# A change to a kernel

A Trainium2 kernel in raw Bass. Each change is traced through the code before it is run; then its result is given, and at the end why.

## The inputs

From the reference program:

~~~python
kernel_name = 'mk_adj_resnorm_d4_adj_r2_917f06'
~~~

The reference program's inputs, by name, type and shape:

~~~text
x: float32 [2048, 64]
adj: float32 [2048, 2048]
L0_gnn_W: float32 [128, 64]
L0_gnn_b: float32 [64]
L1_gnn_t: float32 [1]
L1_gnn_B: float32 [64, 64]
L1_gnn_W1: float32 [65, 128]
L1_gnn_b1: float32 [128]
L1_gnn_W2: float32 [128, 64]
L1_gnn_b2: float32 [64]
L2_gnn_weight: float32 [64, 64]
L2_gnn_bias: float32 [64]
L3_gnn_kernel: float32 [64, 64]
L3_gnn_bias: float32 [64]
~~~

## The kernel

This version passes the check below. Parts that the changes do not touch are left out, as marked.

~~~python
from contextlib import ExitStack
import numpy as np
import concourse.bass as bass
from concourse import mybir
ALU = mybir.AluOpType
ACT = mybir.ActivationFunctionType
AX_X = mybir.AxisListType.X
F32 = mybir.dt.float32
F16 = mybir.dt.float16
BF16 = mybir.dt.bfloat16
I32 = mybir.dt.int32
I16 = mybir.dt.int16
U16 = mybir.dt.uint16
RMAX = bass.bass_isa.ReduceOp.max
P = 128
QD = 32
NQ = P // QD
CW = 512
# ... lines 19 to 30 left out
def gnn_kernel(nc, x, adj, wpack, cpack, out):
    N, D = x.shape
    NB = N // P
    NE = N // CW
    NR = NB // NE
# ... lines 36 to 39 left out
    CR, CTOT = column_ranges(CCOLS)
    PART_SCALE = [None, 4096.0, 4096.0, 16384.0]
    SUM_SCALE = [None, 1 / 4096.0, 2.0 ** (127 - NEIGHBOURS) / 4096.0, 1 / 16384.0]
    with ExitStack() as ctx:
# ... lines 44 to 47 left out
        def sem(name):
            return ctx.enter_context(nc.semaphore(name))
        stage = sb("stage", [P, SLOTS, NQ, QROWS], F32)
        AT = sb("AT", [P, NB, NE, CW], BF16)
        WT = sb("WT", [P, NE, NB, CW], I16)
        XP = sb("XP", [P, 2, NB, 2 * D], F16)
        X = sb("X", [P, NB, D], F32)
        Z = sb("Z", [P, NB, D], F32)
        XB = sb("XB", [P, NB, D], F32)
        weights = sb("weights", [P, WTOT], F32)
        cb = sb("cb", [P, CTOT], BF16)
# ... lines 59 to 66 left out
        root = sb("root", [P, NE, 2, NR], F32)
        power = sb("power", [P, 2, NB], F32)
        wmean = sb("wmean", [P, len(CENTRED)], F32)
        xmean = sb("xmean", [P, NB], F32)
# ... lines 71 to 86 left out
        xs = sb("xs", [P, 8], F32)
        xt0 = diag[:].rearrange("p c n -> p (c n)").bitcast(F32).rearrange("p (k n) -> p k n", k=2)
        sumL, xtL, hid = stage[:, 0], stage[:, 2], stage[:, 3]
        psS = [psum(f"psS{i}", [P, CW], F32) for i in range(2)]
        psC = [psum(f"psC{i}", [P, CW], F32) for i in range(2)]
        psN = [psum(f"psN{i}", [P, CW], F32) for i in range(2)]
        psX = psum("psX", [P, CW], F32)
        psH = psum("psH", [P, CW], F32)
        x_loaded = sem("x_loaded")
        consts_loaded = sem("consts_loaded")
        own_weights_loaded = sem("own_weights_loaded")
        weights_loaded = sem("weights_loaded")
        filled = [sem(f"filled{i}") for i in range(ALL_SLOTS)]
        transposed = sem("transposed")
        h_bias_ready = sem("h_bias_ready")
# ... lines 102 to 107 stand in the diff
        counts_taken = sem("counts_taken")
        deg_ready = sem("deg_ready")
        deg_taken = sem("deg_taken")
# ... lines 111 to 113 left out
        sum_ready = sem("sum_ready")
# ... lines 115 to 119 left out
        z_ready = sem("z_ready")
        z_taken = sem("z_taken")
# ... lines 122 to 128 left out
        root_ready = sem("root_ready")
        x_ready = sem("x_ready")
# ... lines 131 to 135 left out
        n2_ready = sem("n2_ready")
        nroot_ready = sem("nroot_ready")
        atanh_in = sem("atanh_in")
# ... lines 139 to 145 stand in the diff
        def W(name, upto=None):
            return weights[:, WR[name][0]:WR[upto or name][1]]
        def C(name):
            return cb[:, CR[name][0]:CR[name][1]]
        def chunk(e, n=1):
            return slice(NR * e, NR * (e + n))
        def layer_chunk(l, e):
            return NE * l + e
        def parts_count(l, e):
            return 1 if l == 0 else 2 + layer_chunk(l - 1, e)
        def per_node(row):
            return row.unsqueeze(2).to_broadcast([P, row.shape[1], D])
        def per_feature(row, n=NR):
            return row.unsqueeze(1).to_broadcast([P, n, D])
        def natural(cols):
# ... lines 161 to 171 stand in the diff
            return sum(slot_of(k) == slot_of(m) for k in range(m))
        def slot(s):
            if s < SLOTS:
                return stage[:, s]
            flat = WT[:, s // 2].rearrange("p k n -> p (k n)").bitcast(F32)
            return flat[:, (s % 2) * N:(s % 2 + 1) * N].rearrange("p (Q j) -> p Q j", Q=NQ)
        CHAIN = NB // 2
        def chain_block(bank, k):
            return (NB - 1 if bank == 0 else CHAIN - 1) - k
# ... lines 181 to 186 stand in the diff
            def load_lower(m):
                if m >= ALL_SLOTS:
                    sp.wait_ge(transposed, m - 8 + 1 if m < 12 else m - 6 + 1)
                for q in range(NQ // 2):
                    sp.dma_start(slot(slot_of(m))[QD * q:QD * (q + 1)], ad[m, q]
# ... lines 192 to 220 stand in the diff
                pool.wait_ge(ss_ready, e + 1)
                nc.gpsimd.tensor_tensor(ssroot[:, chunk(e)], ss[:, chunk(e)], power[:, 0, 0:NR],
                                        ALU.pow).then_inc(ssroot_ready, 1)
            def var_root(l, e):
                pool.wait_ge(var_ready, layer_chunk(l, e) + 1)
                n = 2 if l == 2 else 1
                nc.gpsimd.tensor_tensor(root[:, e, 0:n], var[:, e, 0:n], power[:, 0:n, 0:NR],
                                        ALU.pow).then_inc(root_ready, 1)
            def diagonals(e):
                pool.wait_ge(deg_taken, e + 1)
                nc.gpsimd.tensor_tensor(diag[:, chunk(e)], C("paired").unsqueeze(1).to_broadcast([P, NR, P]),
                                        ndeg[:, chunk(e)].unsqueeze(2).to_broadcast([P, NR, P]), ALU.mult
                                        ).then_inc(diag_ready, 1)
            def residual(l, e):
                pool.wait_ge(x_ready, layer_chunk(l - 1, e) + 1)
                if l == 1 and e == 0:
                    pool.wait_ge(centred, 1)
                nc.gpsimd.tensor_tensor(XB[:, chunk(e)], X[:, chunk(e)], per_feature(W(f"b{l}")),
                                        ALU.add).then_inc(xb_ready, 1)
            def norm_root(h):
                pool.wait_ge(n2_ready, h + 1)
                cs = chunk(2 * h, 2)
                nc.gpsimd.tensor_tensor(nroot[:, cs], n2[:, cs], power[:, 1, 0:2 * NR], ALU.pow
                                        ).then_inc(nroot_ready, 1)
            nc.gpsimd.memset(power[:, 0], -0.5)
            nc.gpsimd.memset(v[:, :, D:D + 1], LN_EPS)
            nc.gpsimd.memset(power[:, 1], 0.5).then_inc(power_ready, 1)
# ... lines 248 to 275 stand in the diff
                var_root(3, e)
        @block.scalar
        def _(act):
            def load_upper(m):
                if m >= ALL_SLOTS:
                    act.wait_ge(transposed, m - 8 + 1 if m < 12 else m - 6 + 1)
# ... lines 282 to 287 stand in the diff
                    act.wait_ge(scale_ready, 1)
                if l == 0 and e >= 2:
                    act.wait_ge(z_ready, e - 1)
                to = xt0[:, e % 2] if l == 0 else xtL[:, e]
                scale = xs[:, 3:4] if l == 0 else SUM_SCALE[1]
                nc.scalar.activation(to, psX[:], ACT.Copy, scale=scale).then_inc(xt_taken, 1)
            def take_counts(e):
                act.wait_ge(counts_ready, e + 1)
                if e >= 2:
                    act.wait_ge(chain_ready, NB * (e - 2) + 2)
                nc.scalar.activation(cnt[:, e % 2].rearrange("p r (k h) b -> p (r k) h b", h=2), natural(psH[:]),
                                     ACT.Copy).then_inc(counts_taken, 1)
            def take_sum(l, e):
                i = layer_chunk(l, e)
                act.wait_ge(sum_ready, i + 1)
# ... lines 303 to 305 left out
                scale = xs[:, 3:4] if l == 0 else SUM_SCALE[l]
                nc.scalar.activation(to.rearrange("p (k h b) -> p k h b", h=2, b=QD), natural(sum_bank(l, e)[:]),
                                     ACT.Copy, scale=scale).then_inc(sum_taken, 1)
# ... lines 309 to 313 left out
            def take_hidden(e):
# ... lines 315 to 317 left out
                nc.scalar.activation(hid[:, e], psX[:], ACT.Tanh, bias=W("h_bias")).then_inc(hid_taken, 1)
            def squares(l, e):
                act.wait_ge(dense_taken, layer_chunk(l, e) + 1)
                nc.scalar.activation(v[:, chunk(e), 0:D], t[:, chunk(e)], ACT.Square, scale=0.125
                                     ).then_inc(square_ready, 1)
            def norm_tanh(e):
                act.wait_ge(norm_ready, e + 1)
                nc.scalar.activation(tanh[:, chunk(e)], norm[:, chunk(e)], ACT.Tanh).then_inc(tanh_ready, 1)
            def norm_squares(e):
                act.wait_ge(dense_ready, layer_chunk(3, e) + 1)
                rows = dense_bank(3, e)[:].rearrange("p (r f) -> p r f", r=NR)[:, :, D:2 * D]
                nc.scalar.activation(v[:, chunk(e), 0:D], rows, ACT.Square).then_inc(sq_ready, 1)
            def project(e):
                act.wait_ge(gain_ready, e // 2 + 1)
                rows = dense_bank(3, e)[:].rearrange("p (r f) -> p r f", r=NR)[:, :, 0:D]
                for r in range(NR):
# ... lines 334 to 345 stand in the diff
                nc.scalar.activation(logs[:, 0, cs], norm[:, cs], ACT.Ln, bias=1.0, scale=1.0)
# ... lines 347 to 372 stand in the diff
                    take_xt(1, 1)
                    take_hidden(1)
            for n in range(CHAIN_IN_SUMS[3], CHAIN_LOOP):
                take_chain(n)
            take_sum(1, 0)
            take_xt(1, 2)
            take_sum(1, 1)
# ... lines 380 to 386 stand in the diff
            take_hidden(3)
            take_sum(1, 3)
            squares(1, 2)
            squares(1, 3)
            take_sum(2, 0)
            take_sum(2, 1)
            squares(2, 0)
            take_sum(2, 2)
            squares(2, 1)
# ... lines 396 to 403 stand in the diff
            take_sum(3, 1)
            norm_squares(0)
# ... lines 406 to 413 left out
            take_logs(1)
            squares(3, 0)
# ... lines 416 to 425 stand in the diff
            def step(ins):
                steps[0] += 1
                ins.then_inc(dve_step, 1)
                dve.wait_ge(dve_step, steps[0])
            def transposes(m):
                e, r = m // NR, m % NR
                dve.wait_ge(filled[slot_of(m)], 16 * NQ * (fills_before(m) + 1))
                halves = slot(slot_of(m)).rearrange("p Q j -> p (Q j)").bitcast(BF16).rearrange(
                    "p (k h c a w) -> p k h c a w", k=2, h=2, a=QD, w=2)
                to = AT[:, :, e, P * r:P * (r + 1)].rearrange("p c (k b h) -> p k c b h", k=2, h=2)
                nc.vector.transpose(to[:, :, :, :, 0], halves[:, :, 0, :, :, 1])
                nc.vector.transpose(to[:, :, :, :, 1], halves[:, :, 1, :, :, 1]).then_inc(transposed, 1)
            def split(l, e, rows, scale):
                parts = XP[:, l % 2, chunk(e)]
# ... lines 440 to 449 stand in the diff
                step(nc.vector.tensor_scalar(degp[:, cs], psH[:, cs], 1.0, 1.0, ALU.add, ALU.max))
                step(nc.vector.scalar_tensor_tensor(floor[:, cs], degp[:, cs], 1e-24, degp[:, cs], ALU.mult, ALU.mult))
                nc.vector.tensor_scalar(ndeg[:, cs], psH[:, cs], -1.0, None, ALU.mult).then_inc(deg_taken, 1)
            def activate0(e):
                rows = psN[0][:, 0:NR * D].rearrange("p (r f) -> p r f", r=NR)
                dve.wait_ge(dz_ready, e + 1)
                dve.wait_ge(dense_ready, e + 1)
                nc.vector.tensor_tensor(t[:, chunk(e)], rows, Z[:, chunk(e)], ALU.add).then_inc(dense_taken, 1)
                dve.wait_ge(dense_taken, e + 1)
                step(nc.vector.tensor_scalar(y[:], t[:, chunk(e)], 0.0, None, ALU.max))
                step(nc.vector.tensor_tensor(u[:], y[:], y[:], ALU.mult))
                step(nc.vector.tensor_reduce(ss[:, chunk(e)], u[:], AX_X, ALU.add))
                nc.vector.tensor_tensor(ss[:, chunk(e)], ss[:, chunk(e)], floor[:, chunk(e)], ALU.max
                                        ).then_inc(ss_ready, 1)
                step(nc.vector.tensor_reduce(ymean[:], y[:], AX_X, ALU.add))
                step(nc.vector.scalar_tensor_tensor(y[:], per_node(ymean[:]), -1.0 / D, y[:], ALU.mult, ALU.add))
            def combine0(e):
                te = t[:, chunk(e)]
                dve.wait_ge(ssroot_ready, e + 1)
                step(nc.vector.tensor_tensor(te, y[:], per_node(ssroot[:, chunk(e)]), ALU.mult))
                step(nc.vector.tensor_tensor(te, te, XB[:, chunk(e)], ALU.add))
                step(nc.vector.tensor_tensor(u[:], te, te, ALU.mult))
                step(nc.vector.tensor_reduce(var[:, e, 1], u[:], AX_X, ALU.add))
                nc.vector.tensor_scalar(var[:, e, 0], var[:, e, 1], 1.0 / D, LN_EPS, ALU.mult, ALU.add
                                        ).then_inc(var_ready, 1)
            def variance(l, e):
                i = layer_chunk(l, e)
                dve.wait_ge(square_ready, i - NE + 1)
                if l == 2:
                    step(nc.vector.tensor_reduce(var[:, e, 1], v[:, chunk(e), 0:D], AX_X, ALU.add))
                    nc.vector.tensor_scalar(var[:, e, 0], var[:, e, 1], LN_EPS, None, ALU.add).then_inc(var_ready, 1)
                else:
                    nc.vector.tensor_reduce(var[:, e, 0], v[:, chunk(e)], AX_X, ALU.add).then_inc(var_ready, 1)
            def normalise(l, e):
                i = layer_chunk(l, e)
# ... lines 485 to 492 stand in the diff
                rows = dense_bank(l, e)[:, 0:NR * D].rearrange("p (r f) -> p r f", r=NR)
# ... lines 494 to 500 stand in the diff
                nc.vector.tensor_scalar(norm[:, cs], norm[:, cs], 8.0, 10.0, ALU.mult, ALU.min).then_inc(norm_ready, 1)
                dve.wait_ge(norm_ready, e + 1)
# ... lines 503 to 513 stand in the diff
                dve.wait_ge(sq_ready, 2 * h + 2)
                nc.vector.tensor_reduce(n2[:, cs], v[:, cs, 0:D], AX_X, ALU.add).then_inc(n2_ready, 1)
                dve.wait_ge(n2_ready, h + 1)
                step(nc.vector.tensor_scalar(n2c[:, cs], n2[:, cs], 1.0, None, ALU.min))
                step(nc.vector.tensor_scalar(p, n2c[:, cs], 1.0 / 13, None, ALU.mult))
                for odd in (11, 9, 7, 5, 3):
                    step(nc.vector.scalar_tensor_tensor(p, p, 1.0 / odd, n2c[:, cs], ALU.add, ALU.mult))
                step(nc.vector.tensor_scalar(g, n2c[:, cs], 0.0625, None, ALU.is_ge))
            def log_in(h):
                cs = chunk(2 * h, 2)
                n, p, q = norm[:, cs], series[:, cs], inv[:, cs]
                dve.wait_ge(nroot_ready, h + 1)
                nc.vector.tensor_scalar(n, nroot[:, cs], 0.999, None, ALU.min).then_inc(atanh_in, 1)
# ... lines 527 to 530 left out
            def log_map(h):
                cs = chunk(2 * h, 2)
                p, g, q, w = series[:, cs], large[:, cs], inv[:, cs], gain[:, cs]
                dve.wait_ge(ln_ready, h + 1)
                step(nc.vector.tensor_tensor(w, logs[:, 0, cs], logs[:, 1, cs], ALU.subtract))
                step(nc.vector.scalar_tensor_tensor(w, w, 0.5, p, ALU.mult, ALU.subtract))
                step(nc.vector.tensor_tensor(w, w, g, ALU.mult))
                step(nc.vector.tensor_tensor(w, w, p, ALU.add))
                nc.vector.tensor_tensor(w, w, q, ALU.mult).then_inc(gain_ready, 1)
            def add_projected(e):
# ... lines 541 to 543 left out
                nc.vector.tensor_tensor(t[:, chunk(e)], t[:, chunk(e)], XB[:, chunk(e)], ALU.add
                                        ).then_inc(dense_taken, 1)
            dve.wait_ge(x_loaded, 16 * NQ)
# ... lines 547 to 594 stand in the diff
            normalise(1, 0)
            variance(1, 1)
            add_residual(1, 2)
            normalise(1, 1)
            variance(1, 2)
            add_residual(1, 3)
            normalise(1, 2)
            variance(1, 3)
            normalise(1, 3)
# ... lines 604 to 618 stand in the diff
            norm_in(1)
            log_in(1)
# ... lines 621 to 624 left out
            variance(3, 1)
            add_projected(2)
# ... lines 627 to 634 stand in the diff
                bank = sum_bank(l, e)[:]
                if c % NR == 0:
                    pe.wait_ge(parts_ready, parts_count(l, c // NR))
                if c == 0:
                    if l == 0 and e >= 1:
                        pe.wait_ge(sum_taken, e)
                    if l == 1 and e == 1:
                        pe.wait_ge(z_taken, NE)
                    if l == 1 and e == 2:
                        pe.wait_ge(sum_taken, NE)
                    if l == 1 and e == 3:
                        pe.wait_ge(chain_taken, CHAIN_ALL)
                    if l >= 2:
                        pe.wait_ge(sum_taken, layer_chunk(l - 1, e) + 1)
                if l == 2 and c == 0:
                    pe.wait_ge(chain_taken, NB * (e + 1))
                matrix = WT[:, e, c].bitcast(BF16) if l == 2 else AT[:, c, e]
                last = c == NB - 1 and l >= 2
                ins = nc.tensor.matmul(bank, XP[:, l % 2, c], matrix, start=(c == 0), stop=last)
                if last:
                    ins.then_inc(sum_ready, 1)
            def sums(l, e, groups):
                for g in groups:
                    for c in range(NR * g, NR * (g + 1)):
                        sum_block(l, e, c)
            def add_own(l, e):
                if l == 1:
                    pe.wait_ge(diag_ready, e + 1)
                for r in range(NR):
                    c = NR * e + r
                    ins = nc.tensor.matmul(sum_bank(l, e)[:, P * r:P * (r + 1)], XP[:, l % 2, c],
                                           diag[:, c] if l == 1 else C("paired"), start=False, stop=(r == NR - 1))
                ins.then_inc(sum_ready, 1)
            def transpose_x(l, e):
                j = NE * l + e
                if j >= 1:
                    pe.wait_ge(xt_taken, j)
                if l == 1 and e >= 1:
                    pe.wait_ge(hid_taken, e)
                pe.wait_ge(parts_ready, parts_count(l, e))
                for r in range(NR):
                    ins = nc.tensor.matmul(psX[:, P * r:P * (r + 1)], XP[:, l % 2, NR * e + r], C("ident"),
                                           start=True, stop=True)
                ins.then_inc(xt_ready, 1)
            def own_part(e):
# ... lines 680 to 689 stand in the diff
                if e >= 1:
                    pe.wait_ge(deg_taken, e)
                for k in range(NR):
                    for g in range(NQ):
# ... lines 694 to 699 stand in the diff
                    c = NR * e + r
                    ins = nc.tensor.matmul(psH[:, c:c + 1], cnt[:, e % 2, r].rearrange("p Q b -> p (Q b)"),
                                           C("each"), start=True, stop=True)
                ins.then_inc(deg_ready, 1)
# ... lines 704 to 709 stand in the diff
                    nc.tensor.matmul(acc, C(f"begin{bank}"), cnt[:, e % 2].rearrange("p r (k h) b -> p (r k) b h", h=2),
                                     start=True, stop=False)
                else:
                    nc.tensor.matmul(acc, C("past"), AT[:, c + 1, e], start=False, stop=False,
                                     skip_group_check=True)
                nc.tensor.matmul(acc, C("own"), AT[:, c, e], start=False, stop=True,
                                 skip_group_check=(k > 0)).then_inc(chain_ready, 1)
            def hidden(e):
# ... lines 718 to 720 left out
                nc.tensor.matmul(psX[:], W("W1"), xtL[:, e], start=True, stop=True).then_inc(hid_ready, 1)
            def dense(l, e):
                i = layer_chunk(l, e)
                bank = dense_bank(l, e)
                pe.wait_ge(sum_taken, i + 1)
                if l == 0:
                    pe.wait_ge(dense_taken, e) if e else pe.wait_ge(z_taken, NE)
# ... lines 728 to 746 left out
                for r in range(NR):
                    cols = slice(P * r, P * (r + 1))
                    to = bank[:, D * r:D * (r + 1)]
                    if l == 0:
                        ins = nc.tensor.matmul(to, sum0[:, e % 2, cols], W("WB"), start=True, stop=True)
                    if l == 1:
                        nc.tensor.matmul(to, hid[:, e, cols], W("W2"), start=True, stop=False)
                        ins = nc.tensor.matmul(to, sumL[:, e, cols], W("BT"), start=False, stop=True)
                    if l == 2:
                        ins = nc.tensor.matmul(to, sumL[:, e, cols], W("WL2"), start=True, stop=True)
                    if l == 3:
                        ins = nc.tensor.matmul(bank[:, 2 * D * r:2 * D * (r + 1)], sumL[:, e, cols], W("K", "I"),
                                               start=True, stop=True)
                ins.then_inc(dense_ready, 1)
            every = range(NE)
# ... lines 762 to 792 stand in the diff
            counts(e)
            sums(0, e, range(0, 2))
            degrees(e)
            sums(0, e, range(2, 4))
            add_own(0, e)
            for n in range(CHAIN_IN_SUMS[e], CHAIN_LOOP):
                chain(n)
                k = n - CHAIN_IN_SUMS[e] - 2
# ... lines 801 to 809 stand in the diff
            sums(1, 1, late)
            add_own(1, 1)
            dense(1, 0)
            hidden(2)
            for n in range(CHAIN_LOOP, CHAIN_ALL):
                chain(n)
                k = 2 * (n - CHAIN_LOOP)
                if k < 12:
                    sum_block(1, 2, k)
                    sum_block(1, 2, k + 1)
            dense(1, 1)
            transpose_x(1, 3)
            sums(1, 2, late)
            add_own(1, 2)
# ... lines 824 to 854 left out
def packed_weights(inputs):
# ... lines 856 to 861 left out
    cols = {
# ... lines 863 to 870 left out
def packed_constants():
    j1, j = np.meshgrid(np.arange(P), np.arange(P), indexing="ij")
    same = j1 // QD == j // QD
    step, top = float(P), float(P * NEIGHBOURS)
# ... lines 875 to 878 left out
    paired = j1 == (j // (2 * QD) * 2 + j % 2) * QD + j % (2 * QD) // 2
    count = 1.0 * (np.arange(P)[:, None] // QD == np.arange(QD)[None, :])
    cols = {"ident": np.eye(P), "paired": 1.0 * paired, "own": own, "past": block - own,
# ... lines 882 to 901 left out
~~~

## The check

Each version is built for the chip and then run in the instruction-level simulator with its race detector on. The run must end, and the outputs must be finite and agree with the reference within bounds. A version can fail by a data race, a semaphore race, a deadlock, NaN or inf, wrong values, a read of memory that it has not written, or a refusal by the build. The simulator fills memory that was never written with NaN and refuses most reads of bytes that still belong to an earlier tile.

## Change 1, to the kernel above

~~~diff
--- before.py
+++ after.py
@@ -102,6 +102,9 @@
         xmax_ready = sem("xmax_ready")
         xmax_all = sem("xmax_all")
         scale_ready = sem("scale_ready")
+        inverse_ready = sem("inverse_ready")
+        high_ready = sem("high_ready")
+        z_biased = sem("z_biased")
         pool_step = sem("pool_step")
         parts_ready = sem("parts_ready")
         counts_ready = sem("counts_ready")
@@ -139,7 +142,6 @@
         ln_ready = sem("ln_ready")
         gain_ready = sem("gain_ready")
         projected = sem("projected")
-        x_rescaled = sem("x_rescaled")
         power_ready = sem("power_ready")
         centred = sem("centred")
         stored = sem("stored")
@@ -161,11 +163,17 @@
             return cols.rearrange("p (k b h) -> p k h b", b=QD, h=2)
         def sum_bank(l, e):
             return psS[0] if l == 0 else (psS[1], psN[1], psS[0], psC[0])[e]
+        def z_bank(e):
+            return (psN[0], psN[1], psS[1], psC[0])[e]
         def dense_bank(l, e):
             return psN[0] if l == 0 else (psN[0], psH)[e % 2] if l == 1 else (psN[0], psH, psX, psC[1])[e]
-        CHAIN_IN_SUMS = (0, 11, 27, 42)
-        CHAIN_LOOP = 56
+        CHAIN_IN_SUMS = (0, 6, 23, 40)
+        CHAIN_LOOP = 50
         CHAIN_ALL = NB * NE
+        def chain_in_sums(e):
+            return range(CHAIN_IN_SUMS[e], min(CHAIN_IN_SUMS[e] + NB // 2, NB * e))
+        def chain_after_sums(e):
+            return range(chain_in_sums(e).stop, CHAIN_IN_SUMS[e + 1])
         def slot_of(m):
             return m if m < 8 else m - 8 if m < 12 else m - 6 if m < 14 else m - 14
         def fills_before(m):
@@ -181,6 +189,9 @@
         xd = x.rearrange("(q c b) f -> q b c f", q=NQ, b=QD)
         ad = adj.rearrange("(Q c b) (q j) -> c q b Q j", Q=NQ, c=NB, q=NQ)
         od = out.rearrange("(q c b) f -> q b c f", q=NQ, b=QD)
+        def store(queue, h, q):
+            cs = chunk(2 * h, 2)
+            queue.dma_start(od[q][:, cs], X[QD * q:QD * (q + 1), cs]).then_inc(stored, 16)
         block = ctx.enter_context(nc.Block())
         @block.sync
         def _(sp):
@@ -192,29 +203,31 @@
                                  ).then_inc(filled[slot_of(m)], 16)
             for q in range(NQ // 2):
                 sp.dma_start(X[QD * q:QD * (q + 1)], xd[q]).then_inc(x_loaded, 16)
-            sp.dma_start(cb[:].bitcast(U16), cpack).then_inc(consts_loaded, 16)
             first = WR["WB"][0]
             load_lower(0)
+            sp.dma_start(cb[:].bitcast(U16), cpack).then_inc(consts_loaded, 16)
             sp.dma_start(weights[:, 0:first], wpack[:, 0:first]).then_inc(own_weights_loaded, 16)
             for m in range(1, NR):
                 load_lower(m)
             sp.dma_start(weights[:, first:WTOT], wpack[:, first:WTOT]).then_inc(weights_loaded, 16)
             for m in range(NR, NB):
                 load_lower(m)
-            for e in range(NE):
-                if e < 2:
-                    sp.wait_ge(x_rescaled, e + 1)
-                else:
-                    sp.wait_ge(x_ready, layer_chunk(3, e - 2) + 1)
-                for q in range(NQ):
-                    sp.dma_start(od[q][:, chunk(e)], X[QD * q:QD * (q + 1), chunk(e)]).then_inc(stored, 16)
-            sp.wait_ge(stored, 16 * NE * NQ)
+            sp.wait_ge(x_ready, layer_chunk(3, 1) + 1)
+            for q in range(NQ):
+                store(sp, 0, q)
+            sp.wait_ge(x_ready, layer_chunk(3, 3) + 1)
+            for q in range(NQ // 2):
+                store(sp, 1, q)
+            sp.wait_ge(stored, 16 * 2 * NQ)
         @block.gpsimd
         def _(pool):
+            def add_bias(e):
+                pool.wait_ge(z_taken, e + 1)
+                nc.gpsimd.tensor_tensor(Z[:, chunk(e)], Z[:, chunk(e)], per_feature(W("b0")), ALU.add
+                                        ).then_inc(z_biased, 1)
             def weigh(e):
                 pool.wait_ge(deg_taken, e + 1)
-                if e == 0:
-                    pool.wait_ge(z_taken, NE)
+                pool.wait_ge(z_biased, e + 1)
                 nc.gpsimd.tensor_tensor(Z[:, chunk(e)], Z[:, chunk(e)], per_node(degp[:, chunk(e)]),
                                         ALU.mult).then_inc(dz_ready, 1)
             def l2_root(e):
@@ -248,28 +261,35 @@
             pool.wait_ge(power_ready, 1)
             pool.wait_ge(xmax_ready, 1)
             nc.gpsimd.partition_all_reduce(xs[:, 1:2], xs[:, 0:1], P, RMAX).then_inc(xmax_all, 1)
+            pool.wait_ge(own_weights_loaded, 16)
+            for e in range(NE):
+                add_bias(e)
             pool.wait_ge(consts_loaded, 16)
-            for e in range(NE - 1):
+            for e in range(NE - 2):
                 weigh(e)
-                if e >= 1:
-                    residual(1, e - 1)
                 l2_root(e)
                 var_root(0, e)
                 diagonals(e)
-            weigh(NE - 1)
-            residual(1, NE - 2)
-            l2_root(NE - 1)
-            diagonals(NE - 1)
-            var_root(0, NE - 1)
-            residual(1, NE - 1)
+            e = NE - 2
+            weigh(e)
+            l2_root(e)
+            weigh(e + 1)
+            residual(1, 0)
+            var_root(0, e)
+            diagonals(e)
+            residual(1, 1)
+            l2_root(e + 1)
+            diagonals(e + 1)
+            residual(1, 2)
+            var_root(0, e + 1)
+            residual(1, 3)
             for e in range(NE):
                 var_root(1, e)
                 residual(2, e)
-            var_root(2, 0)
-            for e in range(1, NE):
+            for e in range(NE):
                 var_root(2, e)
-                residual(3, e - 1)
-            residual(3, NE - 1)
+            for e in range(NE):
+                residual(3, e)
             for h in range(2):
                 norm_root(h)
             for e in range(NE):
@@ -282,6 +302,13 @@
                 for q in range(NQ // 2, NQ):
                     act.dma_start(slot(slot_of(m))[QD * q:QD * (q + 1)], ad[m, q]
                                   ).then_inc(filled[slot_of(m)], 16)
+            def split_high():
+                act.wait_ge(inverse_ready, 1)
+                nc.scalar.activation(XP[:, 0, :, 0:D], X[:], ACT.Copy, scale=xs[:, 4:5]).then_inc(high_ready, 1)
+            def take_z(e):
+                act.wait_ge(z_ready, e + 1)
+                nc.scalar.activation(Z[:, chunk(e)], z_bank(e)[:, 0:NR * D].rearrange("p (r f) -> p r f", r=NR),
+                                     ACT.Copy).then_inc(z_taken, 1)
             def take_xt(l, e):
                 act.wait_ge(xt_ready, NE * l + e + 1)
                 if l == 0 and e == 0:
@@ -334,12 +361,6 @@
                     c = NR * e + r
                     ins = nc.scalar.activation(t[:, c], rows[:, r], ACT.Copy, scale=gain[:, c:c + 1])
                 ins.then_inc(projected, 1)
-            def rescale(e):
-                act.wait_ge(root_ready, layer_chunk(3, e) + 1)
-                for r in range(NR):
-                    c = NR * e + r
-                    ins = nc.scalar.activation(X[:, c], t[:, c], ACT.Copy, scale=root[:, e, 0, r:r + 1])
-                ins.then_inc(x_rescaled, 1)
             def take_logs(h):
                 act.wait_ge(atanh_in, h + 1)
                 cs = chunk(2 * h, 2)
@@ -347,26 +368,41 @@
                 nc.scalar.activation(logs[:, 1, cs], norm[:, cs], ACT.Ln, bias=1.0, scale=-1.0).then_inc(ln_ready, 1)
             for q in range(NQ // 2, NQ):
                 act.dma_start(X[QD * q:QD * (q + 1)], xd[q]).then_inc(x_loaded, 16)
-            for m in range(NR):
+            for m in range(NR + 1):
                 load_upper(m)
-            for e in range(NE):
-                take_xt(0, e)
-                load_upper(NR + e)
+            split_high()
+            take_xt(0, 0)
+            load_upper(5)
+            take_xt(0, 1)
+            load_upper(6)
+            take_z(0)
+            take_xt(0, 2)
+            load_upper(7)
+            take_z(1)
+            take_xt(0, 3)
+            load_upper(8)
+            take_z(2)
+            load_upper(9)
+            take_z(3)
+            load_upper(10)
+            load_upper(11)
             for e in range(NE):
                 take_counts(e)
                 if e >= 1 and e < 3:
-                    for n in range(CHAIN_IN_SUMS[e], NB * e):
+                    for n in chain_in_sums(e):
                         take_chain(n)
+                        if n == CHAIN_IN_SUMS[1] + 5:
+                            load_upper(14)
                 take_sum(0, e)
                 if e < 3:
-                    for n in range(NB * e, CHAIN_IN_SUMS[e + 1]):
+                    for n in chain_after_sums(e):
                         take_chain(n)
-                        if e == 0 and n < 4:
-                            load_upper(8 + n)
-                        if e == 1 and n < NB + 2:
-                            load_upper(n - NB + 12)
-                        if e == 1 and n >= NB + 4 and n < NB + 6:
-                            load_upper(n - NB + 10)
+                        if n == 1:
+                            load_upper(12)
+                        if n == CHAIN_IN_SUMS[1] - 1:
+                            load_upper(13)
+                        if n == NB + 1:
+                            load_upper(15)
                 if e == 2:
                     take_xt(1, 0)
                     take_hidden(0)
@@ -380,7 +416,8 @@
             take_hidden(2)
             for n in range(CHAIN_LOOP, CHAIN_ALL):
                 take_chain(n)
-            squares(1, 0)
+                if n == CHAIN_LOOP + 1:
+                    squares(1, 0)
             take_xt(1, 3)
             take_sum(1, 2)
             squares(1, 1)
@@ -396,8 +433,8 @@
             take_sum(2, 3)
             norm_tanh(0)
             squares(2, 2)
+            squares(2, 3)
             norm_tanh(1)
-            squares(2, 3)
             norm_tanh(2)
             norm_tanh(3)
             take_sum(3, 0)
@@ -416,10 +453,11 @@
             squares(3, 1)
             project(2)
             project(3)
-            rescale(0)
-            rescale(1)
             squares(3, 2)
             squares(3, 3)
+            act.wait_ge(x_ready, layer_chunk(3, 3) + 1)
+            for q in range(NQ // 2, NQ):
+                store(act, 1, q)
         @block.vector
         def _(dve):
             steps = [0]
@@ -440,10 +478,6 @@
                 step(nc.vector.tensor_scalar(parts[:, :, 0:D], rows, scale, None, ALU.mult))
                 nc.vector.scalar_tensor_tensor(parts[:, :, D:2 * D], rows, scale, parts[:, :, 0:D],
                                                ALU.mult, ALU.subtract).then_inc(parts_ready, 1)
-            def take_z(e):
-                dve.wait_ge(z_ready, e + 1)
-                rows = psN[e % 2][:, 0:NR * D].rearrange("p (r f) -> p r f", r=NR)
-                nc.vector.tensor_tensor(Z[:, chunk(e)], rows, per_feature(W("b0")), ALU.add).then_inc(z_taken, 1)
             def take_degrees(e):
                 cs = chunk(e)
                 dve.wait_ge(deg_ready, e + 1)
@@ -485,8 +519,8 @@
                 dve.wait_ge(root_ready, i + 1)
                 nc.vector.tensor_tensor(X[:, chunk(e)], t[:, chunk(e)], per_node(root[:, e, 0]), ALU.mult
                                         ).then_inc(x_ready, 1)
-                dve.wait_ge(x_ready, i + 1 if l < 3 else i - 1)
                 if l < 2:
+                    dve.wait_ge(x_ready, i + 1)
                     split(l + 1, e, X[:, chunk(e)], PART_SCALE[l + 1])
             def add_residual(l, e):
                 i = layer_chunk(l, e)
@@ -494,7 +528,7 @@
                 dve.wait_ge(xb_ready, i - NE + 1)
                 dve.wait_ge(dense_ready, i + 1)
                 nc.vector.tensor_tensor(t[:, chunk(e)], rows, XB[:, chunk(e)], ALU.add).then_inc(dense_taken, 1)
-            def exp_map(e):
+            def exp_gain(e):
                 cs = chunk(e)
                 dve.wait_ge(root_ready, layer_chunk(2, e) + 1)
                 step(nc.vector.tensor_tensor(norm[:, cs], root[:, e, 0], root[:, e, 1], ALU.mult))
@@ -503,11 +537,12 @@
                 step(nc.vector.tensor_scalar(gain[:, cs], norm[:, cs], 1e-8, None, ALU.add))
                 step(nc.vector.reciprocal(gain[:, cs], gain[:, cs]))
                 step(nc.vector.tensor_tensor(gain[:, cs], gain[:, cs], root[:, e, 0], ALU.mult))
+            def exp_map(e):
+                cs = chunk(e)
                 dve.wait_ge(tanh_ready, e + 1)
                 step(nc.vector.tensor_tensor(gain[:, cs], gain[:, cs], tanh[:, cs], ALU.mult))
                 step(nc.vector.tensor_tensor(u[:], t[:, cs], per_node(gain[:, cs]), ALU.mult))
                 split(3, e, u[:], PART_SCALE[3])
-                normalise(2, e)
             def norm_in(h):
                 cs = chunk(2 * h, 2)
                 p, g = series[:, cs], large[:, cs]
@@ -547,48 +582,53 @@
             nc.vector.tensor_reduce(xs[:, 0:1], X[:].rearrange("p c f -> p (c f)"), AX_X, ALU.max,
                                     apply_absolute_value=True).then_inc(xmax_ready, 1)
             step(nc.vector.tensor_reduce(xmean[:], X[:], AX_X, ALU.add))
+            transposes(0)
             dve.wait_ge(xmax_all, 1)
             step(nc.vector.tensor_scalar(xs[:, 2:3].bitcast(I32), xs[:, 1:2].bitcast(I32), 0x7F800000, None,
                                          ALU.bitwise_and))
             step(nc.vector.tensor_scalar(xs[:, 2:3], xs[:, 2:3], 2.0 ** -100, 2.0 ** 100, ALU.max, ALU.min))
             nc.vector.tensor_scalar(xs[:, 3:4], xs[:, 2:3], 2.0 ** -14, None, ALU.mult).then_inc(scale_ready, 1)
             dve.wait_ge(scale_ready, 1)
-            step(nc.vector.reciprocal(xs[:, 4:5], xs[:, 3:4]))
-            step(nc.vector.tensor_scalar(XP[:, 0, :, 0:D], X[:], xs[:, 4:5], None, ALU.mult))
+            nc.vector.reciprocal(xs[:, 4:5], xs[:, 3:4]).then_inc(inverse_ready, 1)
+            nc.vector.scalar_tensor_tensor(XB[:], per_node(xmean[:]), -1.0 / D, X[:], ALU.mult, ALU.add)
+            dve.wait_ge(high_ready, 1)
+            dve.wait_ge(inverse_ready, 1)
             nc.vector.scalar_tensor_tensor(XP[:, 0, :, D:2 * D], X[:], xs[:, 4:5], XP[:, 0, :, 0:D],
                                            ALU.mult, ALU.subtract).then_inc(parts_ready, 1)
-            transposes(0)
-            nc.vector.scalar_tensor_tensor(XB[:], per_node(xmean[:]), -1.0 / D, X[:], ALU.mult, ALU.add)
-            transposes(1)
-            dve.wait_ge(own_weights_loaded, 16)
-            take_z(0)
-            transposes(2)
-            take_z(1)
-            take_z(2)
-            transposes(3)
-            take_z(3)
+            for m in range(1, 7):
+                transposes(m)
             dve.wait_ge(weights_loaded, 16)
             nc.vector.scalar_tensor_tensor(W("h_bias"), W("w1t"), W("t"), W("h_bias"), ALU.mult, ALU.add
                                            ).then_inc(h_bias_ready, 1)
+            take_degrees(0)
+            transposes(7)
+            activate0(0)
+            transposes(8)
+            combine0(0)
+            transposes(9)
+            normalise(0, 0)
+            take_degrees(1)
+            transposes(10)
+            transposes(11)
+            activate0(1)
+            transposes(12)
+            combine0(1)
+            transposes(13)
+            normalise(0, 1)
+            take_degrees(2)
+            transposes(14)
+            transposes(15)
+            activate0(2)
             bundle = W(CENTRED[0], CENTRED[-1]).rearrange("p (k f) -> p k f", f=D)
             step(nc.vector.tensor_reduce(wmean[:], bundle, AX_X, ALU.add))
             nc.vector.scalar_tensor_tensor(bundle, wmean[:].unsqueeze(2).to_broadcast([P, len(CENTRED), D]), -1.0 / D,
                                            bundle, ALU.mult, ALU.add).then_inc(centred, 1)
-            for e in range(NE - 1):
-                transposes(NR * e + 4)
-                if e >= 1:
-                    normalise(0, e - 1)
-                take_degrees(e)
-                transposes(NR * e + 5)
-                transposes(NR * e + 6)
-                activate0(e)
-                transposes(NR * e + 7)
-                combine0(e)
-            normalise(0, NE - 2)
-            take_degrees(NE - 1)
-            activate0(NE - 1)
-            combine0(NE - 1)
-            normalise(0, NE - 1)
+            take_degrees(3)
+            combine0(2)
+            activate0(3)
+            normalise(0, 2)
+            combine0(3)
+            normalise(0, 3)
             add_residual(1, 0)
             variance(1, 0)
             add_residual(1, 1)
@@ -604,15 +644,21 @@
             add_residual(2, 0)
             variance(2, 0)
             add_residual(2, 1)
+            exp_gain(0)
             variance(2, 1)
             exp_map(0)
             add_residual(2, 2)
+            add_residual(2, 3)
+            exp_gain(1)
             variance(2, 2)
             exp_map(1)
-            add_residual(2, 3)
             variance(2, 3)
+            exp_gain(2)
             exp_map(2)
+            exp_gain(3)
             exp_map(3)
+            for e in range(NE):
+                normalise(2, e)
             norm_in(0)
             log_in(0)
             log_map(0)
@@ -627,8 +673,8 @@
             add_projected(3)
             variance(3, 2)
             variance(3, 3)
-            normalise(3, 2)
-            normalise(3, 3)
+            for e in range(NE):
+                normalise(3, e)
         @block.tensor
         def _(pe):
             def sum_block(l, e, c):
@@ -680,10 +726,8 @@
                 pe.wait_ge(xt_taken, e + 1)
                 if e == 0:
                     pe.wait_ge(own_weights_loaded, 16)
-                if e >= 2:
-                    pe.wait_ge(z_taken, e - 1)
                 for r in range(NR):
-                    ins = nc.tensor.matmul(psN[e % 2][:, D * r:D * (r + 1)], xt0[:, e % 2, P * r:P * (r + 1)], W("WA"),
+                    ins = nc.tensor.matmul(z_bank(e)[:, D * r:D * (r + 1)], xt0[:, e % 2, P * r:P * (r + 1)], W("WA"),
                                            start=True, stop=True)
                 ins.then_inc(z_ready, 1)
             def counts(e):
@@ -694,6 +738,24 @@
                         ins = nc.tensor.matmul(psH[QD * g:QD * (g + 1)], C("count"), AT[:, NQ * g + k, e],
                                                start=(k == 0), stop=(k == NR - 1))
                 ins.then_inc(counts_ready, 1)
+            def first_half(h):
+                cols = slice(2 * P * h, 2 * P * (h + 1))
+                pe.wait_ge(transposed, 2 * h + 2)
+                for k in range(NR):
+                    for g in range(NQ):
+                        ins = nc.tensor.matmul(psH[QD * g:QD * (g + 1), cols], C("count"), AT[:, NQ * g + k, 0, cols],
+                                               start=(k == 0), stop=(k == NR - 1))
+                if h == 1:
+                    ins.then_inc(counts_ready, 1)
+                for c in range(NB):
+                    nc.tensor.matmul(psS[0][:, cols], XP[:, 0, c], AT[:, c, 0, cols], start=(c == 0), stop=False)
+                    if h == 1 and c == NB // 2 - 1:
+                        degrees(0)
+                for r in range(2 * h, 2 * h + 2):
+                    ins = nc.tensor.matmul(psS[0][:, P * r:P * (r + 1)], XP[:, 0, r], C("paired"), start=False,
+                                           stop=(r % 2 == 1))
+                if h == 1:
+                    ins.then_inc(sum_ready, 1)
             def degrees(e):
                 pe.wait_ge(counts_taken, e + 1)
                 for r in range(NR):
@@ -704,6 +766,8 @@
             def chain(n):
                 e, k, bank = n // NB, n % NB // 2, n % 2
                 acc, c = psC[bank][:], chain_block(bank, k)
+                if n == 0:
+                    pe.wait_ge(z_taken, NE)
                 if n >= 2:
                     pe.wait_ge(chain_taken, n - 1)
                 if k == 0:
@@ -762,31 +826,36 @@
             late = range(NE - 1, NE)
             pe.wait_ge(consts_loaded, 16)
             transpose_x(0, 0)
-            for e in every:
-                if e + 1 < NE:
-                    transpose_x(0, e + 1)
-                own_part(e)
+            transpose_x(0, 1)
+            own_part(0)
+            transpose_x(0, 2)
+            own_part(1)
+            first_half(0)
+            transpose_x(0, 3)
+            own_part(2)
+            own_part(3)
+            first_half(1)
             for e in range(NE - 1):
-                pe.wait_ge(transposed, NR * (e + 1))
-                counts(e)
-                for c in range(NB):
-                    sum_block(0, e, c)
-                    if c == NB // 2 - 1:
-                        degrees(e)
-                    n = CHAIN_IN_SUMS[e] + c // 2
-                    if c % 2 == 1 and n < NB * e:
-                        chain(n)
-                add_own(0, e)
-                for n in range(NB * e, CHAIN_IN_SUMS[e + 1]):
+                if e >= 1:
+                    pe.wait_ge(transposed, NR * (e + 1))
+                    counts(e)
+                    for c in range(NB):
+                        sum_block(0, e, c)
+                        if c == NB // 2 - 1:
+                            degrees(e)
+                        if c % 2 == 1 and c // 2 < len(chain_in_sums(e)):
+                            chain(chain_in_sums(e)[c // 2])
+                    add_own(0, e)
+                for k, n in enumerate(chain_after_sums(e)):
                     chain(n)
-                    if n % NB == 1:
+                    if k == 1:
                         dense(0, e)
+                    if e == 2 and 2 <= k < 6:
+                        sum_block(1, 0, k - 2)
+                        sum_block(1, 1, k - 2)
             transpose_x(1, 0)
-            sums(1, 0, range(0, 1))
             hidden(0)
-            sums(1, 1, range(0, 1))
             transpose_x(1, 1)
-            sums(1, 0, range(1, 2))
             hidden(1)
             e = NE - 1
             pe.wait_ge(transposed, NB)
@@ -801,9 +870,8 @@
                 if k == -1:
                     dense(0, e)
                 if 0 <= k < 8:
+                    sum_block(1, 0, NR + k)
                     sum_block(1, 1, NR + k)
-                if 8 <= k < 12:
-                    sum_block(1, 0, k)
             sums(1, 0, late)
             add_own(1, 0)
             transpose_x(1, 2)
~~~

### Trace

**1. Hunks, in order.** NB=16, NE=4, NR=4.
- Semaphores: `inverse_ready`, `high_ready` and `z_biased` added, `x_rescaled` removed.
- `z_bank` = psN0, psN1, psS1, psC0. `CHAIN_IN_SUMS` = (0,6,23,40), `CHAIN_LOOP` = 50, plus range helpers.
- `store` writes half of X for one q. SP moves the `cb` load and issues six stores; ACT issues two.
- Pool: `add_bias`; `weigh` waits `z_biased`; roots and residuals reordered.
- ACT: `split_high`, `take_z`, new load positions, `rescale` gone, `squares`/`norm_tanh` reordered.
- DVE: `take_z` gone, `normalise` wait narrowed, `exp_gain` split from `exp_map`, order changed in start-up, layer 0 and layer 2, all `normalise(3, e)` on DVE.
- PE: `own_part` banks, `first_half`, chain wait on `z_taken`, loops rewritten.

**2. Chain ranges.** In sums: e=0 is empty, e=1 is 6..13, e=2 is 23..30. After sums: 0..5, 14..22, 31..39. Then 40..49 and 50..63. ACT and PE use the same ranges, so n runs 0..63 once on each. Chain 16 follows `counts(1)`, 32 follows `counts(2)`, 48 follows `counts(3)`.

**3. Start-up.** DVE: `transposes(0)` needs `filled[0]` = 64, which the unblocked first loads give. `inverse_ready` lets ACT write XP's high half; DVE waits `high_ready` and `inverse_ready`, then increments `parts_ready`. PE sees ACT's bytes through DVE. X was loaded before `inverse_ready`, so ACT's read is ordered. The scale is a [P,1] fp32 operand, legal for ACT. The low part is computed from the stored high part, so ACT's rounding is compensated.

**4. PE against ACT on psX and xt0.** PE: transpose 0, 1, own 0, transpose 2, own 1, `first_half(0)`, transpose 3, own 2, own 3. ACT: xt 0, xt 1, z 0, xt 2, z 1, xt 3, z 2, z 3. `take_xt(0,2)` wants `z_ready` 1, from own 0, which wants `xt_taken` 1 and `own_weights_loaded`. `take_xt(0,3)` wants `z_ready` 2 and transpose 3, which follows `transposed` 2; DVE reaches that with loads 0 and 1. No cycle.

**5. Do the new z banks collide?** psS1 next serves `sum_block(1, 0, ...)`, which has no wait of its own on `z_taken`. It stands behind `chain(0)`, and `if n == 0: pe.wait_ge(z_taken, NE)` covers psC0 and psS1 too. psN0 is covered by `dense(0,0)`, psN1 by `sum_block(1,1,0)`.

**6. `first_half`.** h=0 reads AT columns 0..255 after `transposed` 2; h=1 reads 256..511 after 4. Does the second `start` harm the first half's sums? The Trainium skill's PSUM page says it clears bits across the bank and quadrants, not data. First-half counts and sums, including both `paired` products, are complete, so their data stays. `degrees(0)` overwrites psH columns 0..3 only after `counts_taken` 1. The single `sum_ready` increment is at h=1.

**7. xt0 aliases `diag`.** `diagonals(0)` comes after Pool's `add_bias(3)`, which waits `z_taken` 4, hence after all `own_part` reads. Closed by `pool.wait_ge(z_taken, e + 1)`.

**8. Z.** ACT writes, Pool adds b0, waits `z_biased`, multiplies, and DVE waits `dz_ready`. b0 lies in the own-weights load that Pool waits for.

**9. Loads.** Load 12 wants `transposed` 7 (`transposes(6)`, early). Load 13 at n=5 wants 8, after `take_degrees(0)`, which `first_half(1)` feeds. Load 14 at n=11 wants 9; DVE needs `dense(0,0)` for that, issued at k=1 before e=1. Load 15 at n=17 wants 10. The `filled` semaphores are never refilled before their wait. xtL and hid are slots 2 and 3, last read by m=10 and 11; PE waited `transposed` 12 before `transpose_x(1,0)`.

**10. DVE, Pool and PE in layer 0.** e=1: `take_degrees(1)` needs PE's `counts(1)`: `transposed` 8 and `deg_taken` 1, both earlier. e=2 needs `transposed` 12; m=10 and 11 precede `activate0(1)`. `sum_block(1,0,0)` at k=2 needs `parts_ready` 2, from `normalise(0,0)`. `transpose_x(1,1)` needs 3, from `normalise(0,1)`, before `take_degrees(2)`. PE then reaches `degrees(3)`.
Pool's `weigh(3)` before `var_root(0,2)` needs `deg_taken` 4, which DVE gives before `combine0(2)`. `residual(1,0)` needs `centred`, given just before that. `residual(1,2)` needs `normalise(0,2)`, which DVE issues before `combine0(3)`; `l2_root(3)` already preceded it on Pool. y and u: `combine0(2)` finishes with them before `activate0(3)`.

**11. Later centring.** `dense(0, 0..2)` now reads WB before the bundle is changed. Is WB in it? WA and b0, the other terms of the same pre-ReLU sum, were used uncentred before as well, and layer 0 centres y itself. That makes a centred WB inconsistent with the passing numbers. The CENTRED list and the waits in `dense` are not printed.

**12. Layer 1 sums.** Blocks 0..3 of both banks come at e=2, 4..11 in n=42..49, 12..15 late. Block 8 needs `parts_ready` 4; `activate0(3)` ahead of `normalise(0,2)` needs `dense(0,3)`, issued at n=41. Chunk 2's pairs at n=50..55 give 0..11. ACT's `squares(1,0)` at n=51 needs `dense_taken` 5, and `dense(1,0)` precedes chain 50.

**13. Layer 2.** DVE gives `dense_taken` 12 before `exp_gain(1)`. ACT runs both last squares before `norm_tanh(1)`; `exp_gain(1)` does not need tanh. `exp_gain` 0..3 and `norm_tanh` 0..3 keep their counts. `add_residual(2,3)` now precedes `exp_map(1)`: a cycle would need PE to want `parts_ready` 11 before `dense(2,3)`. That PE order is left out, a residual risk only. Pool's `var_root(2,0..3)` needs nothing from `residual(3)`. `normalise(2,e)` follows all splits and precedes the log map that frees ACT to overwrite t.

**14. Ending.** Pool reads X for `residual(3,e)` after `x_ready` 9+e. `x_ready` now reaches 16: SP waits 14 for half 0, then 16; ACT waits 16. Stores are 4+2+2 = 8, and `stored` 128 matches. Dropping the layer-3 wait leaves no DVE reader of X. Root for layer 3 is rewritten only after a later variance.

**15. Weighing.** No printed line shows a fault. The riskiest new accesses are the reused z banks, closed by the `z_taken` wait in `chain(0)`, and the split psS0 group, closed by bits-only clearing. What remains is the unprinted PE order around layers 2 and 3, and the CENTRED list. The forecast is a pass.

Verdict before the run: it passes the check (chance of passing: 80 in 100).

### Result

The version passed the check.

## Why change 1 passed

A near version deadlocked:

~~~text
DeadlockException: Deadlock detected!
simulate(): machine quiescent with 28 timeline(s) still parked — deadlock:
  core 0 I-1231: parked on SemWait { wait: SyncWait { sync_type: semaphore, id: 128, ant_name: Some("chain_taken"), wait_mode: sem_ge_imm, wait_value: Some(15), wait_reg: None }, receive_overhead_ns: 29 }
  core 0 I-137: parked on SemWait { wait: SyncWait { sync_type: semaphore, id: 140, ant_name: Some("ss_ready"), wait_mode: sem_ge_imm, wait_value: Some(2), wait_reg: None }, receive_overhead_ns: 35 }
[cut]
~~~

From that version to this one:

~~~diff
--- before.py
+++ after.py
@@ -171,4 +171,8 @@
         CHAIN_LOOP = 50
         CHAIN_ALL = NB * NE
+        def chain_in_sums(e):
+            return range(CHAIN_IN_SUMS[e], min(CHAIN_IN_SUMS[e] + NB // 2, NB * e))
+        def chain_after_sums(e):
+            return range(chain_in_sums(e).stop, CHAIN_IN_SUMS[e + 1])
         def slot_of(m):
             return m if m < 8 else m - 8 if m < 12 else m - 6 if m < 14 else m - 14
@@ -386,5 +390,5 @@
                 take_counts(e)
                 if e >= 1 and e < 3:
-                    for n in range(CHAIN_IN_SUMS[e], NB * e):
+                    for n in chain_in_sums(e):
                         take_chain(n)
                         if n == CHAIN_IN_SUMS[1] + 5:
@@ -392,5 +396,5 @@
                 take_sum(0, e)
                 if e < 3:
-                    for n in range(NB * e, CHAIN_IN_SUMS[e + 1]):
+                    for n in chain_after_sums(e):
                         take_chain(n)
                         if n == 1:
@@ -840,15 +844,14 @@
                         if c == NB // 2 - 1:
                             degrees(e)
-                        n = CHAIN_IN_SUMS[e] + c // 2
-                        if c % 2 == 1 and n < NB * e:
-                            chain(n)
+                        if c % 2 == 1 and c // 2 < len(chain_in_sums(e)):
+                            chain(chain_in_sums(e)[c // 2])
                     add_own(0, e)
-                for n in range(NB * e, CHAIN_IN_SUMS[e + 1]):
+                for k, n in enumerate(chain_after_sums(e)):
                     chain(n)
-                    if n % NB == 1:
+                    if k == 1:
                         dense(0, e)
-                    if e == 2 and NB * e + 2 <= n < NB * e + 6:
-                        sum_block(1, 0, n - NB * e - 2)
-                        sum_block(1, 1, n - NB * e - 2)
+                    if e == 2 and 2 <= k < 6:
+                        sum_block(1, 0, k - 2)
+                        sum_block(1, 1, k - 2)
             transpose_x(1, 0)
             hidden(0)
~~~

The easiest place to break was the numbering of the chain. `CHAIN_IN_SUMS` became `(0, 6, 23, 40)`, but a sums loop issues a chain matmul only on odd `c`, so at most 8 times. `chain_in_sums(e)` caps the range with `min(CHAIN_IN_SUMS[e] + NB // 2, NB * e)`, and `chain_after_sums(e)` starts at that range's `.stop`. PE and ACT use the same ranges: nothing then 0..5; 6..13 then 14..22; 23..30 then 31..39. No number is missing.

The near version lacked the cap. For e=1 PE issued `CHAIN_IN_SUMS[e] + c // 2`, which is 6..13, and resumed at `NB * e` = 16, so 14 and 15 were never issued. ACT took `range(CHAIN_IN_SUMS[e], NB * e)`, 6..15, and `take_chain(14)` has no matmul behind it. `chain_taken` stays at 14, while `chain(16)` executes `pe.wait_ge(chain_taken, n - 1)`, the printed wait for 15. `dense(0, 1)` stood at n=17, after it, so `activate0(1)` never gives `ss_ready` 2, the other printed wait. ACT's own wait is in the cut part, likely `chain_ready`. At e=2, 31 was skipped too. The old starts 11 and 27 left only five chains before 16 and 32, so the cap was not needed. The rule comes from the code: a wait needs its increments to be issued.

The trace in hindsight. The forecast was right. Step 2 decided it, by listing every chain range for both engines, though it did not name the cap of 8 slots per sums loop as the risk; step 15 ranked the reused z banks higher. Those banks are indeed closed by `if n == 0: pe.wait_ge(z_taken, NE)`. Step 13's doubt about the unprinted PE order and step 11's about the unprinted CENTRED list rested on left-out lines; the simulator pass settles both for this check, not for a chip. Step 10's and step 12's counts recompute correctly.

To carry over. When start numbers of interleaved work are retuned, count how many slots the host loop really offers, and check that the next range begins where it stopped, with the same ranges on the producing and the consuming engine.
